# A change to a kernel

A Trainium2 kernel in raw Bass. Each change is traced through the code before it is run; then its result is given, and at the end why.

## The inputs

From the reference program:

~~~python
kernel_name = 'mk_prb_d1_jaxref_r8_ab6775'
_drawn_inputs = setup_inputs
def setup_inputs(seed: int=0):
    np.random.seed(seed)
    _w = jnp.asarray
    def _L0_attn_setup():
        import jax, jax.numpy as jnp
        import numpy as np
        NUM_HEADS = 16
        PAD_ID = 0.0
        key = jax.random.key(seed)
        ks = jax.random.split(key, 9)
        B, T, C = (2, 256, 128)
        x = jax.random.normal(ks[0], (B, T, C), dtype=jnp.float32)
        lim = (6.0 / (C + C)) ** 0.5
        def w(k):
            return jax.random.uniform(k, (C, C), dtype=jnp.float32, minval=-lim, maxval=lim)
        def b(k):
            return jax.random.uniform(k, (C,), dtype=jnp.float32)
        return {'x': x, 'wq_w': w(ks[1]), 'wq_b': b(ks[2]), 'wk_w': w(ks[3]), 'wk_b': b(ks[4]), 'wv_w': w(ks[5]), 'wv_b': b(ks[6]), 'wo_w': w(ks[7]), 'wo_b': b(ks[8])}
    _L0_attn_in = _L0_attn_setup()
    def _L0_ffn_setup():
        import jax, jax.numpy as jnp
        import numpy as np
        N_EXP = 8
        TOP_K = 2
        CAPACITY_FACTOR = 1.25
        key = jax.random.key(seed)
        ks = jax.random.split(key, 5)
        B, T, D = (4, 128, 128)
        H = 4 * D
        E = N_EXP
        x = jax.random.normal(ks[0], (B, T, D), jnp.float32)
        gate_w = jax.random.normal(ks[1], (D, E), jnp.float32) * 0.02
        c_fc = jax.random.normal(ks[2], (E, D, H), jnp.float32) * 0.02
        fc_bias = jnp.zeros((E, 1, H), jnp.float32)
        c_proj = jax.random.normal(ks[3], (E, H, D), jnp.float32) * 0.02
        proj_bias = jnp.zeros((E, 1, D), jnp.float32)
        return dict(x=x, gate_w=gate_w, c_fc=c_fc, fc_bias=fc_bias, c_proj=c_proj, proj_bias=proj_bias)
    _L0_ffn_in = _L0_ffn_setup()
    _d = {'L0_attn_x': _L0_attn_in['x'], 'L0_attn_wq_w': _L0_attn_in['wq_w'], 'L0_attn_wq_b': _L0_attn_in['wq_b'], 'L0_attn_wk_w': _L0_attn_in['wk_w'], 'L0_attn_wk_b': _L0_attn_in['wk_b'], 'L0_attn_wv_w': _L0_attn_in['wv_w'], 'L0_attn_wv_b': _L0_attn_in['wv_b'], 'L0_attn_wo_w': _L0_attn_in['wo_w'], 'L0_attn_wo_b': _L0_attn_in['wo_b'], 'L0_ffn_gate_w': _L0_ffn_in['gate_w'], 'L0_ffn_c_fc': _L0_ffn_in['c_fc'], 'L0_ffn_fc_bias': _L0_ffn_in['fc_bias'], 'L0_ffn_c_proj': _L0_ffn_in['c_proj'], 'L0_ffn_proj_bias': _L0_ffn_in['proj_bias']}
    _x0 = _d['L0_attn_x']
    _d['L0_attn_x'] = jax.random.normal(jax.random.fold_in(jax.random.key(seed), 1), (8, 512, 128), dtype=_x0.dtype)
    del _x0
    return _d
def setup_inputs(seed=0):
    import zlib
    import numpy as np
    out = dict(_drawn_inputs(seed))
    spreads = {'L0_ffn_fc_bias': (0.0, 0.625), 'L0_ffn_proj_bias': (0.0, 0.1)}
    factors = {'L0_attn_wk_b': 8.0}
    for name, (base, spread) in spreads.items():
        noise = np.random.default_rng([zlib.crc32(name.encode()), seed]).standard_normal(out[name].shape)
        drawn = base * np.exp(spread * noise) if base else spread * noise
        out[name] = jnp.asarray(drawn.astype(out[name].dtype))
    for name, factor in factors.items():
        out[name] = (out[name] * factor).astype(out[name].dtype)
    return out
~~~

## The kernel

This version passes the check below. Parts that the changes do not touch are left out, as marked.

~~~python
from contextlib import ExitStack
import concourse.bass as bass
from concourse import mybir
from concourse.alu_op_type import AluOpType as ALU
F32 = mybir.dt.float32
F32R = mybir.dt.float32r
I32 = mybir.dt.int32
ACT = mybir.ActivationFunctionType
AX = mybir.AxisListType
P = 128
B, T, C = 8, 512, 128
H, DH = 16, 8
E, TOPK = 8, 2
HID = 4 * C
N = B * T
CAP = int(1.25 * N * TOPK / E)
SLOTS = E * CAP
NT = N // P
TT = T // P
HC = HID // P
ST = CAP // P
SCALE = float(DH) ** -0.5
EPS = 1e-5
MASKED = -float(2 ** 100)
UH = 8
UNITS = H // UH
GROUPS = 2 * TT
GB = UNITS * GROUPS
LEAD = 8
HALVES = 2 * UNITS
QUAD = 4
STRIP = P // QUAD
ROW_MASK = 3 * DH
ROW_MAX = ROW_MASK + 1
NR_MAX, NR_EXP = ROW_MASK + 1, ROW_MASK + 3
HI, LO = (1, 0), (0, 1)
BIGSLOT = 4.0 * SLOTS
CH = [(0, 512), (512, 512), (1024, 256)]
NCH = len(CH)
KN = TOPK * NT
EXPERTS_AFTER = 3
COMBINED_BY_POOL = 4
N_CONST, N_LATER = 8, 3
WR_DMAS, LOAD_DMAS, MAX_DMAS = 4, 8, 4
ZERO_DMAS = 10
D_FIRST = (LEAD + 4) * 2
D_TURN = GB * 2 + 3
D_EXPERTS_FROM = D_FIRST + EXPERTS_AFTER * D_TURN + D_TURN
GROUPS_BEFORE = (EXPERTS_AFTER + 1) * GB + 4
COMBINED_AT = {GROUPS_BEFORE + 9 + 7 * b: b for b in range(COMBINED_BY_POOL, B - 1)}
class Count:
    def __init__(self, since=0):
        self.count, self.since = 0, since
    def step(self, k=1):
        self.count += k
        self.since += k
    def value(self, k=0):
        return self.count + k
def x_filled(b, g):
    n = b * GB + g
    experts_before = E * HC * NCH if n >= GROUPS_BEFORE else 0
    attn_turned = (n - 2) // GB if n >= 2 else 0
    return 1 + 4 * (n + 1) + (n + 3) // 4 + attn_turned + experts_before
def maxima_taken(m):
    return x_filled(0, 4 * (m - 1)) + 1 if m else 1
BETWEEN = [("rows", 0), ("rows", 1), ("results", 0), ("rows", 2), ("results", 1), ("results", 2)]
D_EXPERT = len(BETWEEN)
def rows_item(e, c):
    return D_EXPERTS_FROM + (NCH + (e - 1) * D_EXPERT + BETWEEN.index(("rows", c)) if e else c)
def results_end(e):
    return D_EXPERTS_FROM + NCH + (e + 1) * D_EXPERT - (NCH if e == E - 1 else 0)
def build(nc, x, wq, wk, wv, gate, wo, bq, bk, bv, bo, c_fc, fcb, c_proj, pjb, ident_d, prefix_d, keys_d, tail_d, out):
    with ExitStack() as ctx:
        def sb(name, shape, dt=F32):
            return ctx.enter_context(nc.sbuf_tensor(name, shape, dt))
        def ps(name, shape=(P, 512)):
            return ctx.enter_context(nc.psum_tensor(name, list(shape), F32))
        def sem(name):
            return ctx.enter_context(nc.semaphore(name))
        q_rows = nc.dram_tensor("q_rows", [B, H, ROW_MASK, T], F32, kind="Internal").ap()
        k_rows = nc.dram_tensor("k_rows", [B, H, ROW_MAX, T], F32, kind="Internal").ap()
        slot_x = nc.dram_tensor("slot_x", [SLOTS, C], F32, kind="Internal").ap()
        slot_y = nc.dram_tensor("slot_y", [SLOTS, C], F32, kind="Internal").ap()
# ... lines 84 to 86 left out
        ones_r = sb("ones_r", [P, P], F32R)
# ... lines 88 to 92 left out
        bv_s, bo_s = sb("bv_s", [P, C]), sb("bo_s", [P, C])
        acc = sb("acc", [P, NT, C])
        xn_all = sb("xn_all", [P, NT, C])
        v_all = sb("v_all", [P, NT, C])
        K = [sb(f"K{u}", [P, 2, T], F32R) for u in range(UNITS)]
        Q = [sb(f"Q{u}", [P, 2, T], F32R) for u in range(UNITS)]
# ... lines 99 to 133 left out
        hot = sb("hot", [P, KN, E], F32R)
# ... lines 135 to 155 left out
        s_xn = sem("s_xn")
        s_tp = sem("s_tp")
        s_bo = sem("s_bo")
# ... lines 159 to 174 left out
        s_prob = sem("s_prob")
        s_slots = sem("s_slots")
        s_put = sem("s_put")
        s_chain = sem("s_chain")
        s_load = [[sem(f"s_load{u}{q}") for q in range(2)] for u in range(UNITS)]
        s_x = sem("s_x")
        s_xd = sem("s_xd")
        s_pv = sem("s_pv")
        s_pvo = sem("s_pvo")
        s_d = sem("s_d")
        s_dd = sem("s_dd")
        s_nm = sem("s_nm")
        s_nq = [sem("s_nq0"), sem("s_nq1")]
        s_vaug = sem("s_vaug")
        s_w = [sem("s_w0"), sem("s_w1")]
        s_xe = sem("s_xe")
        s_xhi = sem("s_xhi")
        s_split = sem("s_split")
        s_zero = sem("s_zero")
        s_slot = sem("s_slot")
        s_get = [sem(f"s_get{b}") for b in range(B)]
        s_comb_p = sem("s_comb_p")
        s_comb = sem("s_comb")
        s_out = sem("s_out")
        x_v = x.rearrange("(n p) c -> p n c", p=P)
        out_v = out.rearrange("(n p) c -> p n c", p=P)
        slot_x_v = slot_x.rearrange("(e s p) c -> e p s c", s=ST, p=P)
        slot_y_v = slot_y.rearrange("(e s p) c -> e p s c", s=ST, p=P)
        def rows(t, b, k=0, n=TT):
            return t[:, bass.ds(b * TT + k, n), :]
        def wait(eng, s, value):
            if value > 0:
                eng.wait_ge(s, value)
        def each_batch(step):
            for b in range(B):
                step(b, b % 2)
        def each_turn(turn):
            for b in range(B):
                turn(b, b == EXPERTS_AFTER, b == B - 1)
        def gathered(b, n):
            n += (b % 4) * TOPK * TT
            return xn_all[:, n, :] if b < 4 else hid_f[:, n * C:(n + 1) * C]
        block = ctx.enter_context(nc.Block())
        @block.sync
        def _(sp):
            def load_x(b):
                sp.dma_start(rows(acc, b), rows(x_v, b)).then_inc(s_xin[b], 16)
            load_x(0)
            sp.dma_start(ident[:], ident_d).then_inc(s_ident, 16)
# ... lines 224 to 227 left out
            sp.dma_start(wvg_s[:, C:C + E], gate).then_inc(s_const, 16)
            sp.dma_start(bv_s[:], bv.to_broadcast([P, C])).then_inc(s_const, 16)
            sp.dma_start(bo_s[:], bo.to_broadcast([P, C])).then_inc(s_const, 16)
            for b in range(2, B):
                load_x(b)
            for t, src in ((prefix, prefix_d), (keys, keys_d), (wo_s, wo)):
                sp.dma_start(t[:], src).then_inc(s_later, 16)
            def write_stacks(b, q):
                sp.wait_ge(s_lo, b * 2 + 2)
                for w, stack in ((0, q_rows), (1, k_rows)):
                    three = stack[b, :, 0:ROW_MASK, :].rearrange("h (c r) t -> h c (r t)", r=3)
                    sp.dma_start(three[:, :, 0:2 * T], parts[w, q].rearrange("p s t -> p (s t)")).then_inc(s_wr[b], 16)
                    sp.dma_start(three[:, :, 2 * T:3 * T], parts[w, q][:, HI[w], :]).then_inc(s_wr[b], 16)
            def load_quad(b, u, q):
                h0 = u * UH + QUAD * q
                if u == 0 and q == 0:
                    sp.wait_ge(s_wr[b], WR_DMAS * 16)
                    sp.wait_ge(s_wm[b % 2], b // 2 * 16 + 16)
                for h in range(QUAD):
                    for tile, stack, n in ((Q[u], q_rows, ROW_MASK), (K[u], k_rows, ROW_MAX)):
                        sp.dma_start(tile[STRIP * h:STRIP * h + n, q, :].bitcast(F32), stack[b, h0 + h]
                                     ).then_inc(s_load[u][q], 16)
            def max_rows(u, q, m):
                sp.wait_ge(s_xd, maxima_taken(m))
                for h in range(QUAD):
                    at = STRIP * h + ROW_MAX
                    sp.dma_start(Q[u][at:at + 2, q, :].bitcast(F32), nmT[q][2 * h:2 * h + 2, :].bitcast(F32)
                                 ).then_inc(s_nq[q], 16)
# ... lines 256 to 260 left out
                write_stacks(b, b % 2)
            load_quad(0, 0, 1)
            for b in range(6, B):
                write_stacks(b, b % 2)
                load_quad(0, 1, b % 2)
            for q in range(2):
                max_rows(0, q, q)
            def load_rows(e):
                sp.dma_start(xe[:], slot_x_v[e]).then_inc(s_xe, 16)
            def load_expert(e):
                q = e % 2
                sp.dma_start(wfc[q][:], c_fc[e]).then_inc(s_w[q], 16)
                sp.dma_start(wpj[q][:], c_pj_v[e]).then_inc(s_w[q], 16)
                sp.dma_start(fcb_s[q][:], fcb[e]).then_inc(s_w[q], 16)
                sp.dma_start(pjb_s[q][:], pjb[e].to_broadcast([P, C])).then_inc(s_w[q], 16)
            def experts():
                sp.wait_ge(s_put, KN * 16)
                load_rows(0)
                for e in range(E):
                    if e < E - 1:
                        sp.wait_ge(s_dd, rows_item(e, NCH - 1) + 1)
                        load_rows(e + 1)
                    sp.wait_ge(s_dd, results_end(e))
                    sp.dma_start(slot_y_v[e], ye[:]).then_inc(s_slot, 16)
                    if e + 2 < E:
                        load_expert(e + 2)
            c_pj_v = c_proj.rearrange("e (h p) c -> e p h c", p=P)
            def turn(b, with_experts, last):
                m = b * HALVES + 2
                if b == B - 2:
                    sp.wait_ge(s_x, x_filled(b, 3))
                    take_pool(0, 2)
                if last:
                    max_rows(1, 0, m)
                    max_rows(1, 1, m + 1)
                    take_pool(2, COMBINED_BY_POOL)
                    return
                sp.wait_ge(s_x, x_filled(b, 3))
                load_quad(b + 1, 0, 0)
                max_rows(1, 0, m)
# ... lines 301 to 314 left out
            def put_out(b):
                sp.dma_start(rows(out_v, b), rows(acc, b)).then_inc(s_out, 16)
            def take_pool(start, stop):
                for b in range(start, stop):
                    sp.wait_ge(s_comb_p, b + 1)
                    put_out(b)
            each_turn(turn)
            for b in range(COMBINED_BY_POOL, B):
                sp.wait_ge(s_comb, b + 1 - COMBINED_BY_POOL)
                put_out(b)
            sp.wait_ge(s_out, B * 16)
        @block.gpsimd
        def _(pool):
            for tile in (*Q, *K):
                nc.gpsimd.memset(tile[:].bitcast(F32), 1.0).then_inc(s_ones, 1)
            pool.wait_ge(s_const, N_CONST * 16)
            pool.wait_ge(s_later, N_LATER * 16)
            nc.gpsimd.memset(ones_r[:].bitcast(F32), 1.0)
            nc.gpsimd.tensor_copy(prefix_r[:], prefix[:]).then_inc(s_prefix, 1)
            def front(b, q):
                pool.wait_ge(s_xn, b + 1)
                pool.wait_ge(s_xT, b + 1)
                wait(pool, s_wm[q], b // 2 * 16)
                if b > 0:
                    add_bv(b - 1)
                nc.gpsimd.tensor_scalar(mrow[q][:], xT[q][0:1, :], 0.0, MASKED, ALU.is_equal, ALU.mult).then_inc(s_mask, 1)
                pool.wait_ge(s_mask, b + 1)
                pool.dma_start(k_rows[bass.ds(b, 1), :, ROW_MASK, :], mrow[q][:, None, :].bitcast(F32).to_broadcast([1, H, T])
                               ).then_inc(s_wm[q], 16)
            def add_bv(b):
                pool.wait_ge(s_ve, b * 2 + 2)
                nc.gpsimd.tensor_tensor(rows(v_all, b), rows(v_all, b), bv_s[:, None, :].to_broadcast([P, TT, C]), ALU.add)
            each_batch(front)
            add_bv(B - 1)
            for n in range(2):
                nc.gpsimd.memset(v_aug[n][:], 0.0).then_inc(s_fill, 1)
                pool.wait_ge(s_fill, 1 + 3 * n)
                for q in range(2):
                    va = v_aug[n][:].rearrange("p j (u r) c -> p (j u) r c", u=UNITS)
                    nc.gpsimd.memset(va[:, :, 4 * q:4 * q + 4, 16 + q], 1.0).then_inc(s_fill, 1)
            steps = [0]
            def link(ins):
                ins.then_inc(s_slots, 1)
                steps[0] += 1
                pool.wait_ge(s_slots, steps[0])
            pool.wait_ge(s_ranks, 1)
            pool.wait_ge(s_scan, 1)
            flat = [t.rearrange("p n e -> p (n e)") for t in (scan[:], total[:], rank[:], hot[:].bitcast(F32))]
            link(nc.gpsimd.tensor_tensor(flat[0], flat[0], flat[1], ALU.subtract))
            link(nc.gpsimd.tensor_tensor(flat[2], flat[0], flat[2], ALU.add))
            nc.gpsimd.tensor_tensor(scan[:], hot[:].bitcast(F32), keys[:, None, E:2 * E].to_broadcast([P, KN, E]), ALU.mult)
            link(nc.gpsimd.tensor_tensor(flat[2], flat[2], flat[3], ALU.mult))
            for half in (4, 2, 1):
                nc.gpsimd.tensor_tensor(rank[:, :, 0:half], rank[:, :, 0:half], rank[:, :, half:2 * half], ALU.add)
                link(nc.gpsimd.tensor_tensor(scan[:, :, 0:half], scan[:, :, 0:half], scan[:, :, half:2 * half], ALU.add))
            r_at, r_base = rank[:, :, 0], scan[:, :, 0]
            link(nc.gpsimd.tensor_scalar(keep[:], r_at, float(CAP), None, ALU.is_lt))
            link(nc.gpsimd.tensor_tensor(slot_f[:], r_at, keep[:], ALU.mult))
            link(nc.gpsimd.tensor_tensor(slot_f[:], slot_f[:], r_base, ALU.add))
            nc.gpsimd.tensor_copy(get_i[:], slot_f[:])
            link(nc.gpsimd.tensor_scalar(put_f[:], keep[:], -BIGSLOT, BIGSLOT, ALU.mult, ALU.add))
            link(nc.gpsimd.tensor_tensor(put_f[:], put_f[:], slot_f[:], ALU.add))
            pool.wait_ge(s_prob, 1)
            nc.gpsimd.tensor_tensor(wgt[:], prob[:], keep[:], ALU.mult)
            link(nc.gpsimd.tensor_copy(put_i[:], put_f[:]))
            for b in range(B):
                pool.wait_ge(s_wr[b], WR_DMAS * 16)
            per = SLOTS * C // P // ZERO_DMAS
            nc.gpsimd.memset(hid_f[:, 0:per], 0.0).then_inc(s_fill, 1)
            pool.wait_ge(s_xn, B)
            nc.gpsimd.tensor_tensor(acc[:], acc[:], bo_s[:, None, :].to_broadcast([P, NT, C]), ALU.add).then_inc(s_bo, 1)
            pool.wait_ge(s_fill, 7)
            for h in range(ZERO_DMAS):
                pool.dma_start(slot_x.rearrange("(p h r) c -> h p (r c)", p=P, h=ZERO_DMAS)[h], hid_f[:, 0:per]
                               ).then_inc(s_zero, 16)
                pool.wait_ge(s_zero, h * 16 + 16)
            for k in range(TOPK):
                for n in range(NT):
                    col = k * NT + n
                    pool.indirect_dma_start(slot_x, bass.IndirectOffsetOnAxis(ap=put_i[:, col:col + 1], axis=0),
                                            xn_all[:, n, :], None, bounds_check=SLOTS - 1, oob_is_err=False
                                            ).then_inc(s_put, 16)
            for e in range(E):
                q = e % 2
                pool.wait_ge(s_w[q], e // 2 * 64 + 64)
                wide = "p (h c) -> p h c"
                nc.gpsimd.tensor_tensor(wfc_parts[q][0][:].rearrange(wide, c=P), wfc[q][:].rearrange(wide, c=P),
                                        ones[:, None, :].to_broadcast([P, HC, P]), ALU.mult).then_inc(s_split, 1)
                pool.wait_ge(s_split, e * 2 + 1)
                nc.gpsimd.tensor_tensor(wfc_parts[q][1][:], wfc[q][:], wfc_parts[q][0][:].bitcast(F32), ALU.subtract
                                        ).then_inc(s_split, 1)
            def combine(b):
                pool.wait_ge(s_get[b], TOPK * TT * 16)
                got = xn_all[:, b * TOPK * TT:(b + 1) * TOPK * TT, :].rearrange("p (k n) c -> p k n c", k=TOPK)
                weights = wgt[:].rearrange("p (k n) -> p k n", k=TOPK)[:, :, b * TT:(b + 1) * TT]
                for k in range(TOPK):
                    last = nc.gpsimd.tensor_tensor(got[:, k], got[:, k],
                                                   weights[:, k, :, None].to_broadcast([P, TT, C]), ALU.mult)
                link(last)
                link(nc.gpsimd.tensor_tensor(rows(acc, b), rows(acc, b), got[:, 0], ALU.add))
                nc.gpsimd.tensor_tensor(rows(acc, b), rows(acc, b), got[:, 1], ALU.add).then_inc(s_comb_p, 1)
            pool.wait_ge(s_slot, E * 16 + 16)
            for b in range(B):
                for k in range(TOPK):
                    for n in range(TT):
                        col = k * NT + b * TT + n
                        pool.indirect_dma_start(gathered(b, k * TT + n), None, slot_y,
                                                bass.IndirectOffsetOnAxis(ap=get_i[:, col:col + 1], axis=0),
                                                bounds_check=SLOTS - 1, oob_is_err=False).then_inc(s_get[b], 16)
                        if 0 < b <= COMBINED_BY_POOL and (k, n) == (0, 2):
                            combine(b - 1)
        @block.scalar
        def _(act):
            def high(b, q):
                if b > 1:
                    act.wait_ge(s_wr[b - 2], WR_DMAS * 16)
                for w, bias in ((0, bq_s), (1, bk_s)):
                    act.wait_ge(s_qk, b * 2 + w + 1)
                    nc.scalar.activation(parts[w, q][:, HI[w], :].bitcast(F32R), bQK[w][:], ACT.Identity, bias=bias[:]
                                         ).then_inc(s_hi, 1)
            def values(b):
                for h in range(2):
                    act.wait_ge(s_vg, b * 2 + h + 1)
                    pv = bD[h][:, 0, 0:2 * (C + E)].rearrange("p (n c) -> p n c", n=2)
                    nc.scalar.copy(rows(v_all, b, 2 * h, 2), pv[:, :, 0:C])
                    nc.scalar.copy(rows(logit, b, 2 * h, 2), pv[:, :, C:C + E]).then_inc(s_ve, 1)
            def front(b, q):
                act.wait_ge(s_var, b + 1)
                if b == 0:
                    act.wait_ge(s_eps, 1)
                nc.scalar.activation(std[q][:], mv[q][:, :, 1], ACT.Sqrt, bias=eps[:]).then_inc(s_std, 1)
                if b > 0:
                    high(b - 1, 1 - q)
                    values(b - 1)
                act.wait_ge(s_tp, b + 1)
                wait(act, s_vg, (b - 1) * 2)
                wait(act, s_mask, b - 1)
                nc.scalar.copy(xT[q], bX[q][:]).then_inc(s_xT, 1)
            each_batch(front)
# ... lines 454 to 461 left out
            def next_x():
                act.wait_ge(s_x, x.value(1))
                return bX[x.value() % 3]
            def taken(ins):
                ins.then_inc(s_xd, 1)
                x.step()
            def maxima(m, q):
                wait(act, s_nq[q], m // 2 * (MAX_DMAS * 16))
                taken(nc.scalar.copy(nmT[q][:], next_x()[0:8, :]))
            def group(b, g, last=False, first=False):
# ... lines 472 to 480 left out
                for i in range(QUAD):
                    if i == 0:
                        wait(act, s_pv, n - 1)
                    if i == 3 and g == 2 and not first:
                        take_attnT()
                    taken(nc.scalar.activation(probs[:, (g % 2) * 4 + i, :], next_x()[:], ACT.Exp, scale=SCALE))
            def take_attnT():
                taken(nc.scalar.copy(attnT[:], next_x()[:]))
            def fill_v(b):
                wait(act, s_pv, (b - 1) * GB)
                if b == 0:
                    act.wait_ge(s_fill, 6)
                va = v_aug[b % 2][:].rearrange("p j (u r) c -> p (j u) r c", u=UNITS)
                vs = rows(v_all, b).rearrange("p j (u r c) -> p (j u) r c", u=UNITS, c=DH)
                for q in range(2):
                    last = nc.scalar.copy(va[:, :, 4 * q:4 * q + 4, DH * q:DH * (q + 1)], vs[:, :, 4 * q:4 * q + 4, :])
                last.then_inc(s_vaug, 1)
            def sums(unit):
                act.wait_ge(s_pv, (unit + 1) * GROUPS)
                nc.scalar.copy(pv_s[:], bPV[:]).then_inc(s_pvo, 1)
            def experts():
                for e in range(E):
                    q = e % 2
                    for c, (c0, w) in enumerate(CH):
                        item = rows_item(e, c)
                        act.wait_ge(s_d, item + 1)
                        nc.scalar.copy(xeT[0][:, c0:c0 + w], bD[item % 2][:, 0, 0:w]).then_inc(s_xhi, 1)
                    for hc in range(HC):
                        for c, (c0, w) in enumerate(CH):
                            taken(nc.scalar.activation(hid[:, hc, c0:c0 + w], next_x()[:, 0:w], ACT.Gelu,
                                                       bias=fcb_s[q][:, hc:hc + 1]))
# ... lines 512 to 515 left out
            def turn(b, with_experts, last):
                for g in range(4, GB):
                    group(b, g, last)
                if last:
                    sums(b * UNITS + 1)
                    take_attnT()
                    return
                for g in range(4):
                    group(b + 1, g)
                if with_experts:
                    experts()
            each_turn(turn)
        @block.vector
        def _(dve):
            chain = [0]
            def link(ins):
                ins.then_inc(s_chain, 1)
                chain[0] += 1
                dve.wait_ge(s_chain, chain[0])
            F = 2
            def moments(b, q):
                dve.wait_ge(s_xin[b], 16)
                for k in range(TT):
                    last = nc.vector.bn_stats(stats[q][:, k, :], rows(acc, b, k, 1).rearrange("p n c -> p (n c)"))
                last.then_inc(s_chain, 1)
                dve.wait_ge(s_chain, b * F + 1 if b == 0 else b * F)
                for k in range(TT):
                    last = nc.vector.bn_aggr(mv[q][:, k, :], stats[q][:, k, :])
                last.then_inc(s_var, 1)
            def norm(b, q):
                dve.wait_ge(s_std, b + 1)
                nc.vector.reciprocal(rstd[q][:], std[q][:]).then_inc(s_chain, 1)
                dve.wait_ge(s_chain, (b + 1) * F if b == B - 1 else (b + 1) * F + 1)
                for k in range(TT):
                    last = nc.vector.tensor_scalar(rows(xn_all, b, k, 1).rearrange("p n c -> p (n c)"),
                                                   rows(acc, b, k, 1).rearrange("p n c -> p (n c)"),
                                                   mv[q][:, k, 0:1], rstd[q][:, k:k + 1], ALU.subtract, ALU.mult)
                last.then_inc(s_xn, 1)
            def late(b, q):
                for w, bias in ((0, bq_s), (1, bk_s)):
                    dve.wait_ge(s_hi, b * 2 + w + 1)
                    nc.vector.scalar_tensor_tensor(out=parts[w, q][:, LO[w], :].bitcast(F32R), in0=bQK[w][:], scalar=bias[:],
                                                   in1=parts[w, q][:, HI[w], :], op0=ALU.add, op1=ALU.subtract).then_inc(s_lo, 1)
            def front(b, q):
                if b < B - 1:
                    moments(b + 1, 1 - q)
                norm(b, q)
                if b > 0:
                    late(b - 1, 1 - q)
# ... lines 565 to 569 left out
            chain[0] = B * F
            dve.wait_ge(s_later, N_LATER * 16)
            lg = logit[:]
            hot_k = hot[:].rearrange("p (k n) e -> p k n e", k=TOPK)
            wide = [P, NT, E]
            dve.wait_ge(s_ve, 2 * B)
            for k in range(TOPK):
                link(nc.vector.tensor_reduce(top[:, k, :], lg, AX.X, ALU.max))
# ... lines 578 to 591 left out
            def chained(ins):
                ins.then_inc(s_chain, 1)
                own.step()
                dve.wait_ge(s_chain, own.value())
            def bank():
                return bD[d.value() % 2]
            def take():
                dve.wait_ge(s_d, d.value(1))
            def scores_max(s):
                q, k = (s // TT) % 2, s % TT
                for pair in range(2):
                    take()
                    nc.vector.tensor_reduce(nmax[q][:, k, 2 * pair:2 * pair + 2], bank()[:], AX.X, ALU.max, negate=True
                                            ).then_inc(s_dd, 1)
                    d.step()
                if k == TT - 1:
                    dve.wait_ge(s_dd, d.value())
                    chained(nc.vector.tensor_copy(nmhl[q][:, :, :, 0], nmax[q][:]))
                    nc.vector.tensor_tensor(nmhl[q][:, :, :, 1], nmax[q][:], nmhl[q][:, :, :, 0].bitcast(F32), ALU.subtract
                                            ).then_inc(s_nm, 1)
            def normalise(u):
                take()
                src = bank()[:, 0, :].rearrange("p (k c) -> p k c", c=P)
                sums = bank()[:, 0, :].rearrange("p (kg c) -> p kg c", c=32)[:, :, 2 * DH:2 * DH + 2]
                chained(nc.vector.reciprocal(rsum[:].rearrange("p k g q -> p (k g) q"), sums))
                for q in range(2):
                    o = attn[:, :, u * 64 + q * 32:u * 64 + (q + 1) * 32].rearrange("p k (g c) -> p k g c", c=DH)
                    i0 = src.rearrange("p k (g c) -> p k g c", c=32)[:, :, :, DH * q:DH * (q + 1)]
                    last = nc.vector.tensor_tensor(o, i0, rsum[:, :, :, q:q + 1].to_broadcast([P, TT, 4, DH]), ALU.mult)
                last.then_inc(s_dd, 1)
                d.step()
            def take_out(b):
                dve.wait_ge(s_bo, 1)
                take()
                nc.vector.tensor_tensor(rows(acc, b), bank()[:, 0, :].rearrange("p (k c) -> p k c", c=C), rows(acc, b), ALU.add
                                        ).then_inc(s_dd, 1)
                d.step()
            def experts():
                def rows_in(e, c):
                    c0, w = CH[c]
                    dve.wait_ge(s_xhi, e * NCH + c + 1)
                    nc.vector.tensor_tensor(xeT[1][:, c0:c0 + w], bank()[:, 0, 0:w], xeT[0][:, c0:c0 + w].bitcast(F32),
                                        ALU.subtract).then_inc(s_dd, 1)
                    d.step()
                def results(e, c):
                    if c == 0:
                        dve.wait_ge(s_slot, e * 16 + 16)
                    take()
                    c0, w = CH[c]
                    k0, nk = c0 // P, w // P
                    nc.vector.tensor_tensor(ye[:, k0:k0 + nk, :], bank()[:, 0, 0:w].rearrange("p (k c) -> p k c", c=C),
                                            pjb_s[e % 2][:, None, :].to_broadcast([P, nk, C]), ALU.add).then_inc(s_dd, 1)
                    d.step()
                for c in range(NCH):
                    rows_in(0, c)
                for e in range(E - 1):
                    for kind, c in BETWEEN:
                        if kind == "rows":
                            rows_in(e + 1, c)
                        else:
                            results(e, c)
                for c in range(NCH):
                    results(E - 1, c)
            def combine(b):
                dve.wait_ge(s_get[b], TOPK * TT * 16)
                dve.wait_ge(s_dd, d.value())
                for k in range(TOPK):
                    for n in range(TT):
                        t, col = b * TT + n, k * NT + b * TT + n
                        last = nc.vector.scalar_tensor_tensor(out=acc[:, t, :], in0=gathered(b, k * TT + n),
                                                              scalar=wgt[:, col:col + 1], in1=acc[:, t, :], op0=ALU.mult,
                                                              op1=ALU.add)
                    if k == 0:
                        chained(last)
                last.then_inc(s_comb, 1)
            def group(b, g, last=False, first=False):
                if not last or g + LEAD < GB:
                    scores_max((g + LEAD) % UH)
                if g == 1 and not first:
                    normalise(1)
                if g == 3 and not first:
                    take_out(b - 1)
                if g == GROUPS + 1:
                    normalise(0)
                if b * GB + g in COMBINED_AT:
                    combine(COMBINED_AT[b * GB + g])
            scores_max(0)
            dve.wait_ge(s_gexp, 1)
            chained(nc.vector.tensor_scalar(kmax[:], gap[:], 1.0, None, ALU.add))
            chained(nc.vector.reciprocal(prob[:, 0:NT], kmax[:]))
            nc.vector.tensor_tensor(prob[:, NT:KN], prob[:, 0:NT], gap[:], ALU.mult).then_inc(s_prob, 1)
            dve.wait_ge(s_ranks, 1)
            for e in range(E):
                last = nc.vector.tensor_tensor_scan(scan[:, :, e], ones[:, 0:KN], total[:, :, e], 0.0, ALU.mult, ALU.add)
# ... lines 686 to 690 left out
            def turn(b, with_experts, last):
                for g in range(4, GB):
                    group(b, g, last)
                if last:
                    dve.wait_ge(s_dd, d.value())
                    normalise(1)
                    take_out(b)
# ... lines 698 to 703 left out
            each_turn(turn)
        @block.tensor
        def _(pe):
            def products(b, q):
                pe.wait_ge(s_xT, b + 1)
                pe.wait_ge(s_const, N_CONST * 16)
                for w, weights in ((0, wq_s), (1, wk_s)):
                    wait(pe, s_lo, b * 2 - 1 + w)
                    nc.tensor.matmul(bQK[w][:], weights[:], xT[q], start=True, stop=True).then_inc(s_qk, 1)
                for h in range(2):
                    wait(pe, s_ve, b * 2 - 1 + h)
                    for n in range(2):
                        k = 2 * h + n
                        last = nc.tensor.matmul(bD[h][:, 0, n * (C + E):(n + 1) * (C + E)], xT[q][:, k * P:(k + 1) * P], wvg_s[:],
                                                start=True, stop=True)
                    last.then_inc(s_vg, 1)
            def front(b, q):
                if b > 0:
                    products(b - 1, 1 - q)
                pe.wait_ge(s_xn, b + 1)
                wait(pe, s_xT, b - 1)
                for k in range(TT):
                    last = nc.tensor.transpose(bX[q][:, k * P:(k + 1) * P], rows(xn_all, b, k, 1).rearrange("p n c -> p (n c)"),
                                               ident[:])
                last.then_inc(s_tp, 1)
            pe.wait_ge(s_ident, 16)
            each_batch(front)
            products(B - 1, 1)
            d = Count()
            def free():
                wait(pe, s_dd, d.value(-1))
                return bD[d.value() % 2]
            def done(ins):
                ins.then_inc(s_d, 1)
                d.step()
            def strip(tile, q, h, rows_used, cols=slice(0, T)):
                return tile[STRIP * h:STRIP * h + rows_used, q, cols]
            x = Count()
            def next_x():
                wait(pe, s_xd, x.value(-2))
                return bX[x.value() % 3]
            def filled(ins):
                ins.then_inc(s_x, 1)
                x.step()
            def scores_for_max(b, u, s, pair):
                q, k = s // TT, s % TT
                if k == 0 and pair == 0:
                    pe.wait_ge(s_load[u][q], b * (LOAD_DMAS * 16) + LOAD_DMAS * 16)
                to = free()
                for n in range(2):
                    h = 2 * pair + n
                    rows_used = slice(STRIP * h, STRIP * h + NR_MAX)
                    last = nc.tensor.matmul(to[:, n, :], Q[u][rows_used, q, k * P:(k + 1) * P], K[u][rows_used, q, :],
                                            start=True, stop=True)
                done(last)
            def maxima(m, q):
                pe.wait_ge(s_nm, m + 1)
                to = next_x()
                for k in range(TT):
                    last = nc.tensor.transpose(to[0:8, k * P:(k + 1) * P],
                                               nmhl[q][:, k, :, :].rearrange("p h s -> p (h s)").bitcast(F32), ident[:])
                filled(last)
            def scores(b, g, h):
                u, q, j = g // GROUPS, (g % GROUPS) // 4, g % 4
                if j == 0 and h == 0:
                    pe.wait_ge(s_nq[q], (b * UNITS + u) * (MAX_DMAS * 16) + MAX_DMAS * 16)
                rows_used = slice(STRIP * h, STRIP * h + NR_EXP)
                filled(nc.tensor.matmul(next_x()[:], K[u][rows_used, q, j * P:(j + 1) * P], Q[u][rows_used, q, :],
                                        start=True, stop=True))
                if h == QUAD - 1:
                    exp_done[b * GB + g] = x.value()
            exp_done = {}
            def with_v(b, g):
                u, q, j = g // GROUPS, (g % GROUPS) // 4, g % 4
                pe.wait_ge(s_xd, exp_done[b * GB + g])
                if g == 0:
                    pe.wait_ge(s_vaug, b + 1)
                if g % GROUPS == 0:
                    wait(pe, s_pvo, b * UNITS + u)
                for h in range(QUAD):
                    last = nc.tensor.matmul(bPV[32 * h:32 * h + 32, :], v_aug[b % 2][:, j, u * UH + QUAD * q + h, :],
                                            probs[:, (g % 2) * 4 + h, :], start=(g % GROUPS == 0),
                                            stop=(g % GROUPS == GROUPS - 1))
                last.then_inc(s_pv, 1)
            def turned(src, to, n=TT):
                for k in range(n):
                    last = nc.tensor.transpose(to[:, k * P:(k + 1) * P], src(k), ident[:])
                return last
            def output_sums(b, u):
                pe.wait_ge(s_pvo, b * UNITS + u + 1)
                done(turned(lambda k: pv_s[:, k * P:(k + 1) * P], free()[:, 0, :]))
            def project(x_since):
                pe.wait_ge(s_xd, x.value(-x_since))
                to = free()
                for k in range(TT):
                    last = nc.tensor.matmul(to[:, 0, k * P:(k + 1) * P], attnT[:, k * P:(k + 1) * P], wo_s[:], start=True,
                                            stop=True)
                done(last)
            def attn_turned(since=2):
                pe.wait_ge(s_dd, d.value(-since))
                filled(turned(lambda k: attn[:, k, :], next_x()))
            def group(b, g, last=False, first=False):
                def ahead(pair):
                    head = g + LEAD
                    if head < GB:
                        scores_for_max(b, head // UH, head % UH, pair)
                    elif not last:
                        scores_for_max(b + 1, 0, head - GB, pair)
                if g % 4 == 1 and not (last and g // 4 == 3):
                    maxima(b * HALVES + g // 4 + 1, (g // 4 + 1) % 2)
                scores(b, g, 0)
                ahead(0)
                scores(b, g, 1)
                ahead(1)
                scores(b, g, 2)
                if g > 0:
                    with_v(b, g - 1)
                elif not first:
                    with_v(b - 1, GB - 1)
                if g == 1 and not first:
                    output_sums(b - 1, 1)
                if g == 2 and not first:
                    attn_turned()
                if g == 3 and not first:
                    project(4)
                if g == GROUPS + 1:
                    output_sums(b, 0)
                scores(b, g, 3)
            def experts():
                def rows_in(e, c):
                    pe.wait_ge(s_xe, e * 16 + 16)
                    c0, w = CH[c]
                    done(turned(lambda k: xe[:, c0 // P + k, :], free()[:, 0, :], w // P))
                    return d.value()
                def up(e, chunks):
                    q = e % 2
                    pe.wait_ge(s_split, e * 2 + 2)
                    for hc in range(HC):
                        for c, (c0, w) in enumerate(CH):
                            if hc == 0:
                                pe.wait_ge(s_xhi, e * NCH + c + 1)
                            hi, lo = (t[:, hc * P:(hc + 1) * P] for t in wfc_parts[q])
                            to = next_x()[:, 0:w]
                            nc.tensor.matmul(to, lo, xeT[0][:, c0:c0 + w], start=True, stop=False)
                            nc.tensor.matmul(to, hi, xeT[0][:, c0:c0 + w], start=False, stop=False)
                            if hc == 0:
                                pe.wait_ge(s_dd, chunks[c])
                            filled(nc.tensor.matmul(to, hi, xeT[1][:, c0:c0 + w], start=False, stop=True))
                            gelu_done[c] = x.value()
                gelu_done = [0] * NCH
                def down(e, c):
                    c0, w = CH[c]
                    pe.wait_ge(s_xd, gelu_done[c])
                    to = free()
                    for k in range(w // P):
                        for hc in range(HC):
                            last = nc.tensor.matmul(to[:, 0, k * P:(k + 1) * P], hid[:, hc, c0 + k * P:c0 + (k + 1) * P],
                                                    wpj[e % 2][:, hc, :], start=(hc == 0), stop=(hc == HC - 1))
                    done(last)
                chunks = [rows_in(0, c) for c in range(NCH)]
                for e in range(E - 1):
                    up(e, chunks)
                    chunks = []
                    for kind, c in BETWEEN:
                        if kind == "rows":
                            chunks.append(rows_in(e + 1, c))
                        else:
                            down(e, c)
                up(E - 1, chunks)
                for c in range(NCH):
                    down(E - 1, c)
            pe.wait_ge(s_ve, 2 * B)
            for pair in range(2):
                scores_for_max(0, 0, 0, pair)
            pe.wait_ge(s_lo, 2 * B)
            for _ in range(6):
                nc.tensor.matmul(bPV[:], ident[:], rows(xn_all, B - 1).rearrange("p n c -> p (n c)"), start=True, stop=True)
            pe.wait_ge(s_prefix, 1)
            pe.wait_ge(s_xT, B)
            pe.wait_ge(s_hot, 1)
            hot_f = hot[:].rearrange("p n e -> p (n e)")
            nc.tensor.matmul(bX[1][:], prefix_r[:], hot_f, start=True, stop=True)
            nc.tensor.matmul(bPV[:], ones_r[:], hot_f, start=True, stop=True).then_inc(s_rank, 1)
            def keep_clock(n):
                for _ in range(n):
                    nc.tensor.matmul(bPV[:], ones_r[:], hot_f, start=True, stop=True)
            for s in range(1, LEAD):
                if s == 2:
                    pe.wait_ge(s_ranks, 1)
                for pair in range(2):
                    if s >= 2:
                        keep_clock(3)
                    scores_for_max(0, 0, s, pair)
                if s == 5:
                    maxima(0, 0)
            keep_clock(4)
            for g in range(4):
                group(0, g, first=True)
            def turn(b, with_experts, last):
                for g in range(4, GB):
                    group(b, g, last)
                if last:
                    with_v(b, GB - 1)
                    output_sums(b, 1)
                    attn_turned(0)
                    project(0)
                    return
                for g in range(4):
                    group(b + 1, g)
                if with_experts:
                    experts()
            each_turn(turn)
def kernel(L0_attn_x, L0_attn_wq_w, L0_attn_wq_b, L0_attn_wk_w, L0_attn_wk_b, L0_attn_wv_w, L0_attn_wv_b, L0_attn_wo_w,
# ... lines 917 to 920 left out
    def turned(w):
        return np.ascontiguousarray(np.asarray(w).T)
    tail = np.zeros((5, 2, T), np.float32)
    tail[0:2, 0] = 1.0
# ... lines 925 to 927 left out
    ins = {
# ... lines 929 to 938 left out
        "keys": np.tile(keys, (P, 1)),
# ... lines 940 to 943 left out
    for name, a in ins.items():
        a = np.ascontiguousarray(a)
        arrays[f"in_{name}"] = a
        args.append(nc.dram_tensor(f"in_{name}", a.shape, mybir.dt.from_np(a.dtype), kind="ExternalInput").ap())
    out = nc.dram_tensor("out_0", [N, C], F32, kind="ExternalOutput").ap()
# ... lines 949 to 952 left out
~~~

## The check

Each version is built for the chip and then run in the instruction-level simulator with its race detector on. The run must end, and the outputs must be finite and agree with the reference within bounds. A version can fail by a data race, a semaphore race, a deadlock, NaN or inf, wrong values, a read of memory that it has not written, or a refusal by the build. The simulator fills memory that was never written with NaN and refuses most reads of bytes that still belong to an earlier tile.

## Change 1, to the kernel above

~~~diff
--- before.py
+++ after.py
@@ -26,7 +26,7 @@
 UNITS = H // UH
 GROUPS = 2 * TT
 GB = UNITS * GROUPS
-LEAD = 8
+LEAD = 7
 HALVES = 2 * UNITS
 QUAD = 4
 STRIP = P // QUAD
@@ -47,7 +47,11 @@
 D_TURN = GB * 2 + 3
 D_EXPERTS_FROM = D_FIRST + EXPERTS_AFTER * D_TURN + D_TURN
 GROUPS_BEFORE = (EXPERTS_AFTER + 1) * GB + 4
-COMBINED_AT = {GROUPS_BEFORE + 9 + 7 * b: b for b in range(COMBINED_BY_POOL, B - 1)}
+def put_after(i):
+    return 1 + i * (GROUPS_BEFORE - 12) // KN
+def got_after(i):
+    return GROUPS_BEFORE + 1 + i * (B * GB - GROUPS_BEFORE - 4) // KN
+COMBINED_AT = {GROUPS_BEFORE + 13 + 7 * b: b for b in range(COMBINED_BY_POOL, B - 1)}
 class Count:
     def __init__(self, since=0):
         self.count, self.since = 0, since
@@ -190,7 +194,7 @@
         s_xe = sem("s_xe")
         s_xhi = sem("s_xhi")
         s_split = sem("s_split")
-        s_zero = sem("s_zero")
+        s_zero = [sem("s_zero0"), sem("s_zero1")]
         s_slot = sem("s_slot")
         s_get = [sem(f"s_get{b}") for b in range(B)]
         s_comb_p = sem("s_comb_p")
@@ -276,10 +280,12 @@
             def experts():
                 sp.wait_ge(s_put, KN * 16)
                 load_rows(0)
+                sp.wait_ge(s_dd, rows_item(0, NCH - 1) + 1)
+                load_rows(1)
                 for e in range(E):
-                    if e < E - 1:
-                        sp.wait_ge(s_dd, rows_item(e, NCH - 1) + 1)
-                        load_rows(e + 1)
+                    if e + 2 < E:
+                        sp.wait_ge(s_dd, rows_item(e + 1, NCH - 1) + 1)
+                        load_rows(e + 2)
                     sp.wait_ge(s_dd, results_end(e))
                     sp.dma_start(slot_y_v[e], ye[:]).then_inc(s_slot, 16)
                     if e + 2 < E:
@@ -381,19 +387,24 @@
                 pool.wait_ge(s_wr[b], WR_DMAS * 16)
             per = SLOTS * C // P // ZERO_DMAS
             nc.gpsimd.memset(hid_f[:, 0:per], 0.0).then_inc(s_fill, 1)
-            pool.wait_ge(s_xn, B)
-            nc.gpsimd.tensor_tensor(acc[:], acc[:], bo_s[:, None, :].to_broadcast([P, NT, C]), ALU.add).then_inc(s_bo, 1)
             pool.wait_ge(s_fill, 7)
             for h in range(ZERO_DMAS):
                 pool.dma_start(slot_x.rearrange("(p h r) c -> h p (r c)", p=P, h=ZERO_DMAS)[h], hid_f[:, 0:per]
-                               ).then_inc(s_zero, 16)
-                pool.wait_ge(s_zero, h * 16 + 16)
+                               ).then_inc(s_zero[h % 2], 16)
+                wait(pool, s_zero[1 - h % 2], (h + 1) // 2 * 16)
+            pool.wait_ge(s_xn, B)
+            pool.wait_ge(s_zero[(ZERO_DMAS - 1) % 2], ZERO_DMAS // 2 * 16)
             for k in range(TOPK):
                 for n in range(NT):
                     col = k * NT + n
+                    pool.wait_ge(s_pv, put_after(col))
                     pool.indirect_dma_start(slot_x, bass.IndirectOffsetOnAxis(ap=put_i[:, col:col + 1], axis=0),
                                             xn_all[:, n, :], None, bounds_check=SLOTS - 1, oob_is_err=False
                                             ).then_inc(s_put, 16)
+                    if col < 2 * B and col % 2 == 1:
+                        b = col // 2
+                        nc.gpsimd.tensor_tensor(rows(acc, b), rows(acc, b), bo_s[:, None, :].to_broadcast([P, TT, C]),
+                                                ALU.add).then_inc(s_bo, 1)
             for e in range(E):
                 q = e % 2
                 pool.wait_ge(s_w[q], e // 2 * 64 + 64)
@@ -418,6 +429,7 @@
                 for k in range(TOPK):
                     for n in range(TT):
                         col = k * NT + b * TT + n
+                        pool.wait_ge(s_pv, got_after((b * TOPK + k) * TT + n))
                         pool.indirect_dma_start(gathered(b, k * TT + n), None, slot_y,
                                                 bass.IndirectOffsetOnAxis(ap=get_i[:, col:col + 1], axis=0),
                                                 bounds_check=SLOTS - 1, oob_is_err=False).then_inc(s_get[b], 16)
@@ -621,7 +633,7 @@
                 last.then_inc(s_dd, 1)
                 d.step()
             def take_out(b):
-                dve.wait_ge(s_bo, 1)
+                dve.wait_ge(s_bo, b + 1)
                 take()
                 nc.vector.tensor_tensor(rows(acc, b), bank()[:, 0, :].rearrange("p (k c) -> p k c", c=C), rows(acc, b), ALU.add
                                         ).then_inc(s_dd, 1)
@@ -730,6 +742,7 @@
             each_batch(front)
             products(B - 1, 1)
             d = Count()
+            hot_f = hot[:].rearrange("p n e -> p (n e)")
             def free():
                 wait(pe, s_dd, d.value(-1))
                 return bD[d.value() % 2]
@@ -809,6 +822,8 @@
                         scores_for_max(b, head // UH, head % UH, pair)
                     elif not last:
                         scores_for_max(b + 1, 0, head - GB, pair)
+                    else:
+                        nc.tensor.matmul(free()[:, 1, :], ones_r[:], hot_f, start=True, stop=True)
                 if g % 4 == 1 and not (last and g // 4 == 3):
                     maxima(b * HALVES + g // 4 + 1, (g // 4 + 1) % 2)
                 scores(b, g, 0)
@@ -881,7 +896,6 @@
             pe.wait_ge(s_prefix, 1)
             pe.wait_ge(s_xT, B)
             pe.wait_ge(s_hot, 1)
-            hot_f = hot[:].rearrange("p n e -> p (n e)")
             nc.tensor.matmul(bX[1][:], prefix_r[:], hot_f, start=True, stop=True)
             nc.tensor.matmul(bPV[:], ones_r[:], hot_f, start=True, stop=True).then_inc(s_rank, 1)
             def keep_clock(n):
@@ -892,7 +906,7 @@
                     pe.wait_ge(s_ranks, 1)
                 for pair in range(2):
                     if s >= 2:
-                        keep_clock(3)
+                        keep_clock(8 if (s, pair) == (2, 0) else 3)
                     scores_for_max(0, 0, s, pair)
                 if s == 5:
                     maxima(0, 0)
~~~

### Trace

1. Hunks in order.
- `LEAD` 8 to 7: feeds `D_FIRST`, the score prologue, `head`, and the bD item numbers.
- `put_after`, `got_after` are new; `COMBINED_AT` moves from +9 to +13.
- `s_zero` becomes a pair of semaphores.
- Sync `experts()`: `load_rows` into the single `xe` goes one expert further ahead.
- Pool: the whole-`acc` bias add is split per batch between the scatters; zero DMAs alternate semaphores; each scatter waits on `s_pv`.
- Pool gathers wait on `s_pv`.
- `take_out` waits `s_bo >= b + 1`.
- PE: `hot_f` is defined earlier; an `else` matmul goes to `free()[:, 1, :]`.
- `keep_clock` runs 8 matmuls once.

2. LEAD counts. TT=4, GROUPS=8, GB=16. The PE prologue emits s=0 and s in 1..6, so 14 d items; groups 0 to 3 add 8, giving 22 = (7+4)*2. A turn has 16 groups of two items plus `output_sums` twice and `project` once: 35 = `D_TURN`. Experts begin at 22+3*35+35 = 162. ACT reads `bD[item % 2]`, and PE stands at d=162 there, so bank and number agree. The vector prologue loop over s is in lines 686 to 690, left out. Its printed group form `scores_max((g + LEAD) % UH)` matches PE's `head % UH`: g=0 gives 7, g=9 gives head 16, s=0 of the next batch, on both sides.

3. Does `maxima` now run before its maxima exist? `maxima` at g=4j+1 needs scores s up to head 4j+7. With LEAD 7 that head is issued in group 4j, immediately before. PE waits `s_nm >= m + 1`; VectorE makes it from items PE already marked done, and its earlier groups hold only items PE issued before. For j=0, head 7 comes in group 0 and maxima(1) in group 1. The prologue `maxima(0, 0)` at s==5 needs s=3 only, and s=5 is still inside range(1, 7). No cycle.

4. Q/K loads. `load_quad(b + 1, 0, 0)` follows `s_x >= x_filled(b, 3)`. Its first reader, head 16, moves from g=8 to g=9, later than before. The maxima of u0 q0 used heads 0..3, issued well before group 3's scores. `x_filled` and `maxima_taken` contain no LEAD, and the x items keep their positions. Lines 301 to 314 are left out, so the other loads are not judged.

5. Zero DMAs. h=0: inc z0, wait value 0, skipped. h=1: inc z1, wait z0>=16. h=2: inc z0, wait z1>=16. h=3: inc z1, wait z0>=32. h=9: inc z1, wait z0>=80. Then `s_zero[1] >= 5*16`. Could two DMAs in flight share one semaphore? h=2 is issued only after z0>=16, h=3 only after z1>=16, so each semaphore has one DMA at a time. That meets the Trainium skill's DMA page, which warns that two DMAs in flight on one semaphore can satisfy a wait early. All ten land before any scatter; their common source `hid_f` is only read.

6. Bias add. `acc` is read by `norm`; `pool.wait_ge(s_xn, B)` still precedes the first add. Columns 1,3,...,15 give b=0..7, each row block once, so `s_bo` reaches 8. `take_out(b)` waits b+1, and all increments come from Pool in order. The add reads `bo_s`, loaded under the `s_const` wait at the head of Pool. The operands lie in SBUF.

7. Can the scatter waits deadlock? `put_after(col)` = 1 + col*56//64: col 0 gives 1, col 15 gives 14, col 32 gives 29, col 63 gives 56. `s_pv` reaches n in global group n. `take_out(0)` is at group 19 and needs col 1, value 1. `take_out(7)` comes after the last group and needs 14. Before experts PE has issued with_v up to `s_pv`=67, above 56. Groups up to 56 need nothing that Pool makes after the scatters: the weight split is waited on only in `up`. Sync's `s_put` wait sits in `experts()`, whose call is left out. Batch 4's first groups, which precede PE's experts, need sync's rows for maxima at group 61, beyond 56.

8. Gather waits. `got_after(i)` = 69 + i*56//64. `s_pv` gets past 68 only after PE leaves experts. PE's experts need Pool's splits, which are issued before Pool's `s_slot` wait. Sync's `take_pool(0, 2)` in turn 6 stands after x_filled(6,3), group 99; pool `combine(1)` is issued after i=18, value 84. `take_pool(2, 4)` needs i=34, value 98, and stands in turn 7. Closed without a cycle.

9. `COMBINED_AT`: b=4 at 109, b=5 at 116, b=6 at 123. Last gathers: i=39 gives 103, i=47 gives 110, i=55 gives 117. VectorE at group 109 has already consumed the items of group 108, so PE can reach group 103; 116 against 110 and 123 against 117 likewise. i=63 gives 124, below the total of 128. Is the attention output added first? `take_out(4)` is at 83, `take_out(5)` at 99, `take_out(6)` at 115, all earlier on the same engine, and `combine` waits `s_dd >= d.value()`. Pool combines batches 0..3, whose last take_out is at group 67, before the experts that its `s_slot` wait follows. The b=7 call is left out.

10. Expert rows. Sync loads 0, waits s_dd>=rows_item(0,2)+1, loads 1. e=0: waits rows_item(1,2)+1, loads 2; e=5: waits rows_item(6,2)+1, loads 7; e=6 and 7 load none. Each wait says VectorE finished the last row chunk, so PE's transposes from `xe` are over, and the previous load had been awaited. Could the new wait hold back the `ye` store that frees it? Rows (e+1,2) is place 3 of `BETWEEN`; `results(e, 0)` before it waits for store e-1, issued in the prior trip. The wait lies before results_end(e), at place 6. No cycle; `ye` is stored before results of e+1 overwrite it.

11. Dummy matmul. It runs only in the last batch, g=9..15. `hot_f` has 64*8=512 columns, one bank; both operands are F32R, in SBUF, and long written (`s_hot` was awaited, and Pool's memset of `ones_r` precedes the increment behind `s_prefix`). At g=9 with d=D, `free()` waits s_dd>=D-1, so item D-2 in that bD is read out. `output_sums` then takes item D in half 0 of the same bD. From g=10, d=D+1: the wait is s_dd>=D, item D-1 is finished, and the dummy writes the other bD while VectorE reads item D. Half 1 is never read again: `normalise` and `take_out` read `[:, 0, :]`. No item is counted on either side, since VectorE skips `scores_max` for g+7>=16. `output_sums` for u=1 and `project` keep their numbering.

12. `keep_clock(8)` writes bPV after `s_ranks >= 1`, the wait that guards ScalarE's rank reads; 3 or 8 repeats meet the same guard. The real group starts bPV with `start=True`. The early `hot_f` is a view only. One more semaphore is used; the printed set does not approach the 256 on the core, of which some are reserved.

13. Weighing: no printed line leads to a fault. The riskiest new access is the dummy write into bD half 1 beside VectorE's reads, closed by `wait(pe, s_dd, d.value(-1))`. The riskiest new wait is the `s_pv` throttle, closed by the margins 103/109, 110/116, 117/123 and 84/99. Residual doubt lies in the left-out vector prologue and sync turn. The forecast is that it passes.

Verdict before the run: it passes the check (chance of passing: 88 in 100).

### Result

The version passed the check. It also gave the right result on a Trainium2 chip.

## Why change 1 passed

A near version failed with a semaphore race:

~~~text
SemaphoreRace: Pool (I-781) waits for semaphore $166 s_zero >= 16, which can be met by Pool (I-778) (incremented it to 16) and also by Pool (I-779) (incremented it to 32): on hardware the wait may pass after either.
~~~

From that version to this one:

~~~diff
--- before.py
+++ after.py
@@ -48,4 +48,8 @@
 D_EXPERTS_FROM = D_FIRST + EXPERTS_AFTER * D_TURN + D_TURN
 GROUPS_BEFORE = (EXPERTS_AFTER + 1) * GB + 4
+def put_after(i):
+    return 1 + i * (GROUPS_BEFORE - 12) // KN
+def got_after(i):
+    return GROUPS_BEFORE + 1 + i * (B * GB - GROUPS_BEFORE - 4) // KN
 COMBINED_AT = {GROUPS_BEFORE + 13 + 7 * b: b for b in range(COMBINED_BY_POOL, B - 1)}
 class Count:
@@ -191,5 +195,5 @@
         s_xhi = sem("s_xhi")
         s_split = sem("s_split")
-        s_zero = sem("s_zero")
+        s_zero = [sem("s_zero0"), sem("s_zero1")]
         s_slot = sem("s_slot")
         s_get = [sem(f"s_get{b}") for b in range(B)]
@@ -387,12 +391,12 @@
             for h in range(ZERO_DMAS):
                 pool.dma_start(slot_x.rearrange("(p h r) c -> h p (r c)", p=P, h=ZERO_DMAS)[h], hid_f[:, 0:per]
-                               ).then_inc(s_zero, 16)
-                wait(pool, s_zero, h * 16)
+                               ).then_inc(s_zero[h % 2], 16)
+                wait(pool, s_zero[1 - h % 2], (h + 1) // 2 * 16)
             pool.wait_ge(s_xn, B)
-            pool.wait_ge(s_zero, ZERO_DMAS * 16)
+            pool.wait_ge(s_zero[(ZERO_DMAS - 1) % 2], ZERO_DMAS // 2 * 16)
             for k in range(TOPK):
                 for n in range(NT):
                     col = k * NT + n
-                    wait(pool, s_put, (col - 1) * 16)
+                    pool.wait_ge(s_pv, put_after(col))
                     pool.indirect_dma_start(slot_x, bass.IndirectOffsetOnAxis(ap=put_i[:, col:col + 1], axis=0),
                                             xn_all[:, n, :], None, bounds_check=SLOTS - 1, oob_is_err=False
@@ -426,8 +430,5 @@
                     for n in range(TT):
                         col = k * NT + b * TT + n
-                        if k * TT + n >= 2:
-                            pool.wait_ge(s_get[b], (k * TT + n - 1) * 16)
-                        elif b > 0:
-                            pool.wait_ge(s_get[b - 1], (TOPK * TT - 1 + k * TT + n) * 16)
+                        pool.wait_ge(s_pv, got_after((b * TOPK + k) * TT + n))
                         pool.indirect_dma_start(gathered(b, k * TT + n), None, slot_y,
                                                 bass.IndirectOffsetOnAxis(ap=get_i[:, col:col + 1], axis=0),
~~~

The version holds because no wait in the zero-fill loop can be met by two different DMAs. DMA h increments `s_zero[h % 2]`, and Pool then waits on the other semaphore. After h=1 it waits for `s_zero[0] >= 16`, which only DMA 0 has incremented. DMA 2 is issued after that wait, and DMA 3 only after `s_zero[1] >= 16`. Each semaphore therefore has at most one DMA in flight. The last trip of the loop awaits 80 on `s_zero[0]`, and the wait before the scatters awaits 80 on `s_zero[1]`.

The near version sent every increment to one `s_zero` and waited `wait(pool, s_zero, h * 16)` after issuing DMA h. At h=1 that asks for 16 with DMAs 0 and 1 both in flight. The message shows exactly this: I-781 waits for 16, which I-778 or I-779 can meet; these are likely DMAs 0 and 1.

The message states the fault, a wait that either of two DMAs can meet; the Trainium skill's page on DMA advises one semaphore per in-flight slot. By the code, the flagged wait only throttled, since the writes are disjoint, `hid_f` is only read, and the scatters followed a wait for the full 160. Harm on a chip from that version was not run.

The near version also throttled scatters and gathers by partial counts of `s_put` and `s_get`. Here `s_pv` throttles them, and the DMA semaphores are awaited at full totals: 1024 for `s_put`, 128 for each `s_get[b]`.

The trace in hindsight. The forecast was right. Step 5 decided it: it unrolled the alternating semaphores and showed one DMA in flight on each. Steps 7 to 9 closed the new `s_pv` waits, and their values recount: 14, 29 and 56 for the scatters; 84, 98, 103, 110, 117 and 124 for the gathers. Steps 2, 4, 7 and 9 left parts open on left-out lines: the vector prologue, the sync turn, the call of `experts()`, and the combine of batch 7. The pass settles those doubts for the simulator, and the right result on the chip shows that such a run ended correctly.

To carry over. When a DMA loop is changed to keep two transfers in flight, check for each intermediate wait that every increment of that semaphore which it does not count is ordered after the wait or after the increments that it counts; alternating two semaphores achieves this if each is awaited before its next use.
